# A change to a kernel

A Trainium2 kernel in Tile for eight cores. Each change is traced through the code before it is run; then its result is given, and at the end why.

## The reference

~~~python
import numpy as np
import jax
import jax.numpy as jnp
def _softmax(x, axis=-1):
    return jax.nn.softmax(x, axis=axis)
def _gelu(x):
    return jax.nn.gelu(x, approximate=True)
def _silu(x):
    return jax.nn.silu(x)
def _sigmoid(x):
    return jax.nn.sigmoid(x)
def _layernorm(x, axis=-1, eps=1e-05):
    m = jnp.mean(x, axis=axis, keepdims=True)
    v = jnp.var(x, axis=axis, keepdims=True)
    return (x - m) / jnp.sqrt(v + eps)
def _scatter_add(tgt, idx, src, axis=0):
    return tgt.at[idx].add(src)
def _segment_sum(src, seg, n):
    return jax.ops.segment_sum(src, seg, n)
kernel_name = 'mk_rec_standalone_d1_rec_r8_b4fa67'
def setup_float32(seed: int=0):
    np.random.seed(seed)
    _w = jnp.asarray
    def _rec_inputs():
        import jax
        import jax.numpy as jnp
        _rk = jax.random.key(0)
        r_x = -9.29491e-05 + 1.00016 * jax.random.normal(jax.random.fold_in(_rk, 1), (2048, 39, 64), jnp.float32)
        return r_x
    r_x = _rec_inputs()
    def _L0_rec_setup():
        import jax, jax.numpy as jnp
        import numpy as np
        key = jax.random.key(0)
        ks = jax.random.split(key, 4)
        B, F, D, A = (256, 39, 64, 64)
        x = jax.random.normal(ks[0], (B, F, D), dtype=jnp.float32)
        W_w = jax.random.normal(ks[1], (D, A), dtype=jnp.float32) * (1.0 / np.sqrt(D))
        b_w = jnp.zeros((A,), dtype=jnp.float32)
        W_h = jax.random.normal(ks[2], (A,), dtype=jnp.float32) * (1.0 / np.sqrt(A))
        b_h = jnp.zeros((1,), dtype=jnp.float32)
        W_p = jax.random.normal(ks[3], (D, 1), dtype=jnp.float32) * (1.0 / np.sqrt(D))
        b_p = jnp.zeros((1,), dtype=jnp.float32)
        return {'x': x, 'W_w': W_w, 'b_w': b_w, 'W_h': W_h, 'b_h': b_h, 'W_p': W_p, 'b_p': b_p}
    _L0_rec_all = _L0_rec_setup()
    _L0_rec_in = {k: v for k, v in _L0_rec_all.items() if k in ('W_w', 'b_w', 'W_h', 'b_h', 'W_p', 'b_p')}
    del _L0_rec_all
    return {'r_x': r_x, 'L0_rec_W_w': _L0_rec_in['W_w'], 'L0_rec_b_w': _L0_rec_in['b_w'], 'L0_rec_W_h': _L0_rec_in['W_h'], 'L0_rec_b_h': _L0_rec_in['b_h'], 'L0_rec_W_p': _L0_rec_in['W_p'], 'L0_rec_b_p': _L0_rec_in['b_p']}
def reference_float32(r_x, L0_rec_W_w, L0_rec_b_w, L0_rec_W_h, L0_rec_b_h, L0_rec_W_p, L0_rec_b_p):
    import jax
    import jax.numpy as jnp
    def _L0_rec_ref(x, W_w, b_w, W_h, b_h, W_p, b_p):
        import jax, jax.numpy as jnp
        import numpy as np
        B, F, D = x.shape
        row, col = np.triu_indices(F, k=1)
        ip = x[:, row, :] * x[:, col, :]
        hidden = jax.nn.relu(jnp.einsum('bpd,da->bpa', ip, W_w) + b_w)
        logits = jnp.einsum('bpa,a->bp', hidden, W_h) + b_h[0]
        a = jax.nn.softmax(logits, axis=1)[:, :, None]
        pooled = jnp.sum(a * ip, axis=1)
        return pooled @ W_p + b_p
    y = _L0_rec_ref(r_x, L0_rec_W_w, L0_rec_b_w, L0_rec_W_h, L0_rec_b_h, L0_rec_W_p, L0_rec_b_p)
    return y
_drawn_inputs = setup_float32
def setup_float32(seed=0):
    import zlib
    import numpy as np
    out = dict(_drawn_inputs(seed))
    spreads = {'L0_rec_b_w': (0.0, 0.1)}
    factors = {}
    for name, (base, spread) in spreads.items():
        noise = np.random.default_rng([zlib.crc32(name.encode()), seed]).standard_normal(out[name].shape)
        drawn = base * np.exp(spread * noise) if base else spread * noise
        out[name] = jnp.asarray(drawn.astype(out[name].dtype))
    for name, factor in factors.items():
        out[name] = (out[name] * factor).astype(out[name].dtype)
    return out
def setup_inputs():
    return {k: jnp.asarray(v).astype(jnp.bfloat16) for k, v in setup_float32(0).items()}
def reference(**inputs):
    out = reference_float32(**{k: v.astype(jnp.float32) for k, v in inputs.items()})
    return jax.tree.map(lambda v: v.astype(jnp.bfloat16), out)
~~~

## The kernel

This version passes the check below.

~~~python
import numpy as np
import concourse.bass as bass
from concourse import mybir
from concourse.masks import make_identity
BF = mybir.dt.bfloat16
F32 = mybir.dt.float32
AF = mybir.ActivationFunctionType
ALU = mybir.AluOpType
AX = mybir.AxisListType
F = 39
D = 64
S = 128
ROW = F
NP = 741
UP = 8
NU = (NP + UP - 1) // UP
TU = 3
TP = UP * TU
NT = (NP + TP - 1) // TP
NB = 10
NH = 8
SEGU = 32
FX = 58
def input_shard_spec():
    return {"r_x": (("core_a", "core_b", "hbm"), None, None)}
def unit_pairs(u):
    return u * UP, min(NP, u * UP + UP)
def tile_pieces(t):
    a, b = t * TP, min(NP, t * TP + TP)
    out = []
    while a < b:
        e = min(b, (a // ROW + 1) * ROW)
        out.append((a, e))
        a = e
    return out
def plan():
    ops = []
    LAT = 260
    seg_of = lambda u: u // SEGU
    nseg = (NU + SEGU - 1) // SEGU
    free = dict(PE=3000, ACT=3000, DVE=3000, POOL=3000)
    tile_eng = {}
    piece_done = {}
    ip_ready = [None] * NU
    dve_q, pool_q = [], []
    next_dve, pool_cur = 0, None
    main_next = 0
    bufs = dict(A0=0, A1=0, D=0)
    relu_q = dict(ACT=[], DVE=[])
    relu_done = {}
    g_todo, lg_todo = [], []
    g_done_t, lg_done_t = [None] * NU, [None] * NU
    seg_cnt = [0] * nseg
    seg_need = [2 * len([u for u in range(NU) if seg_of(u) == s]) for s in range(nseg)]
    seg_open_t = [0] + [None] * (nseg - 1)
    seg_pe_done = [None] * nseg
    evac = {}
    misc = dict(ACT=[], DVE=[])
    tile_units = lambda t: [u for u in range(t * TU, min(NU, t * TU + TU))]
    def tile_free(t):
        if t < NB:
            return True
        return all(g_done_t[u] is not None for u in tile_units(t - NB))
    def ip_cost(eng, n):
        return (66 + 64 * n) / 0.96 if eng == "DVE" else 128 * n * 1.96 + 90
    def finish_tile_piece(t, a, e, when):
        for p in range(a, e):
            piece_done[p] = when + LAT
        for u in tile_units(t):
            if ip_ready[u] is None:
                x, y = unit_pairs(u)
                if all(p in piece_done for p in range(x, y)):
                    ip_ready[u] = max(piece_done[p] for p in range(x, y))
    state = dict(dve_pieces=[], pool_pieces=[], assigned=0)
    assigned = set()
    def lookahead(t):
        n = 0
        u = main_next
        while u < NU and ip_ready[u] is not None and ip_ready[u] <= t + 300:
            n += 1
            u += 1
        return n
    def maybe_seg_done(s, when):
        if seg_cnt[s] == seg_need[s]:
            seg_pe_done[s] = when + LAT
            if s < nseg - 1:
                def mk(bank):
                    def cb(w):
                        evac[(s, bank)] = w
                        if (s, 0) in evac and (s, 1) in evac:
                            r = max(evac[(s, 0)], evac[(s, 1)]) + LAT
                            seg_open_t[s + 1] = r
                            def after_max(w2):
                                def after_exp(w3, h):
                                    misc["DVE"].append((w3 + LAT, ("ttr", s, h), 420, None, 5))
                                for h in (0, 1):
                                    misc["ACT"].append((w2 + LAT, ("exp", s, h), 420, (lambda h: (lambda w3: after_exp(w3, h)))(h), 5))
                            misc["DVE"].append((r, ("max", s), 850, after_max, 5))
                    return cb
                misc["ACT"].append((seg_pe_done[s], ("evac", s, 0), 500, mk(0), 0))
                misc["DVE"].append((seg_pe_done[s], ("evac", s, 1), 620, mk(1), 0))
    t = 3000
    while True:
        done = main_next == NU and not g_todo and not lg_todo and all(x is not None for x in lg_done_t) and not misc["ACT"] and not misc["DVE"]
        if done:
            break
        assert t < 400000, "planner stuck"
        if free["POOL"] <= t:
            if not state["pool_pieces"]:
                base = max(next_dve, main_next // TU)
                cand = None
                for k in range(max(base + 2, 2), min(NT, base + 8)):
                    if k not in assigned and tile_free(k):
                        cand = k
                        break
                if cand is not None and cand < NT - 2:
                    assigned.add(cand)
                    tile_eng[cand] = "POOL"
                    state["pool_pieces"] = [(cand, a, e) for a, e in tile_pieces(cand)]
            if state["pool_pieces"]:
                k, a, e = state["pool_pieces"].pop(0)
                d = ip_cost("POOL", e - a)
                ops.append((t, "POOL", ("ip", k, a, e)))
                free["POOL"] = t + d
                finish_tile_piece(k, a, e, t + d)
        if free["ACT"] <= t:
            pick = None
            for i, m in enumerate(misc["ACT"]):
                if m[0] <= t:
                    pick = i
                    break
            if pick is not None:
                m = misc["ACT"].pop(pick)
                ops.append((t, "ACT", m[1]))
                free["ACT"] = t + m[2]
                if m[3]:
                    m[3](t + m[2])
            elif relu_q["ACT"] and relu_q["ACT"][0][0] <= t:
                r, u, b = relu_q["ACT"].pop(0)
                n = unit_pairs(u)[1] - unit_pairs(u)[0]
                d = (173 + 128 * n) / 1.2
                ops.append((t, "ACT", ("relu", u, b)))
                free["ACT"] = t + d
                bufs[b] = t + d + LAT
                relu_done[u] = t + d + LAT
                lg_todo.append(u)
        if free["DVE"] <= t:
            pick = None
            for i, m in enumerate(misc["DVE"]):
                if m[0] <= t and (m[4] == 0 or lookahead(t) >= 2):
                    pick = i
                    break
            la = lookahead(t)
            can_ip = bool(state["dve_pieces"])
            if not can_ip:
                k = next_dve
                while k in assigned:
                    k += 1
                if k < NT and tile_free(k):
                    can_ip = True
            relu_ok = relu_q["DVE"] and relu_q["DVE"][0][0] <= t
            if pick is not None:
                m = misc["DVE"].pop(pick)
                ops.append((t, "DVE", m[1]))
                free["DVE"] = t + m[2]
                if m[3]:
                    m[3](t + m[2])
            elif relu_ok and (la >= 2 or not can_ip):
                r, u, b = relu_q["DVE"].pop(0)
                n = unit_pairs(u)[1] - unit_pairs(u)[0]
                d = (120 + 128 * n) / 0.96
                ops.append((t, "DVE", ("relu", u, b)))
                free["DVE"] = t + d
                bufs[b] = t + d + LAT
                relu_done[u] = t + d + LAT
                lg_todo.append(u)
            elif can_ip and la < 9:
                if not state["dve_pieces"]:
                    while next_dve in assigned:
                        next_dve += 1
                    assigned.add(next_dve)
                    tile_eng[next_dve] = "DVE"
                    state["dve_pieces"] = [(next_dve, a, e) for a, e in tile_pieces(next_dve)]
                k, a, e = state["dve_pieces"].pop(0)
                d = ip_cost("DVE", e - a)
                ops.append((t, "DVE", ("ip", k, a, e)))
                free["DVE"] = t + d
                finish_tile_piece(k, a, e, t + d)
        if free["PE"] <= t:
            did = False
            u = main_next
            if u < NU and ip_ready[u] is not None and ip_ready[u] <= t:
                b = None
                if bufs["A0"] is not None and bufs["A0"] <= t:
                    b = "A0"
                elif bufs["A1"] is not None and bufs["A1"] <= t:
                    b = "A1"
                elif bufs["D"] is not None and bufs["D"] <= t and u < NU - 2:
                    b = "D"
                if b is not None:
                    ops.append((t, "PE", ("main", u, b)))
                    free["PE"] = t + 290
                    bufs[b] = None
                    relu_q["DVE" if b == "D" else "ACT"].append((t + 290 + LAT, u, b))
                    main_next += 1
                    g_todo.append(u)
                    did = True
            if not did:
                for q, kind, dn in ((lg_todo, "lg", lg_done_t), (g_todo, "g", g_done_t)):
                    for u in q:
                        s = seg_of(u)
                        if seg_open_t[s] is None or seg_open_t[s] > t:
                            continue
                        if kind == "lg" and relu_done[u] > t:
                            continue
                        n = unit_pairs(u)[1] - unit_pairs(u)[0]
                        d = n * 27
                        ops.append((t, "PE", (kind, u)))
                        free["PE"] = t + d
                        dn[u] = t + d
                        q.remove(u)
                        seg_cnt[s] += 1
                        maybe_seg_done(s, t + d)
                        did = True
                        break
                    if did:
                        break
        t += 20
    return ops, t
def kernel(tc, ins, outs):
    nc = tc.nc
    x, Ww, bw = ins["r_x"], ins["L0_rec_W_w"], ins["L0_rec_b_w"]
    Wh, Wp, bp = ins["L0_rec_W_h"], ins["L0_rec_W_p"], ins["L0_rec_b_p"]
    nseg = (NU + SEGU - 1) // SEGU
    ops, _ = plan()
    with tc.sbuf_pool(name="sb", bufs=1) as sb, tc.psum_pool(name="ps", bufs=1) as ps:
        xs = sb.tile([S, 2, F, D], BF, name="xs")
        xT = sb.tile([128, FX, S], BF, name="xT")
        ident = sb.tile([128, 128], BF, name="ident")
        identf = sb.tile([128, 128], F32, name="identf")
        ww = sb.tile([128, D], BF, name="ww")
        whp = sb.tile([128, 2], BF, name="whp")
        b16 = sb.tile([128, 1], BF, name="b16")
        bias = sb.tile([128, 1], F32, name="bias")
        bp16 = sb.tile([128, 1], BF, name="bp16")
        bpf = sb.tile([128, 1], F32, name="bpf")
        ipt = [sb.tile([128, TP * S], BF, name=f"ip{k}") for k in range(NB)]
        hid = [sb.tile([128, UP * S], BF, name=f"hid{k}") for k in range(NH)]
        SEGP = SEGU * UP
        lg = [sb.tile([128, 2, 2, SEGP], F32, name=f"lg{k}") for k in range(nseg - 1)]
        E = sb.tile([128, 2, SEGP], F32, name="E")
        scr = sb.tile([128, 2, SEGP], F32, name="scr")
        nm = sb.tile([128, nseg, 2], F32, name="nm")
        sm = sb.tile([128, nseg, 2], F32, name="sm")
        num = sb.tile([128, nseg, 2], F32, name="num")
        PB = {k: ps.tile([128, UP * S], F32, name=f"P{k}") for k in ("A0", "A1", "D")}
        R = [ps.tile([128, 512], F32, name=f"R{k}") for k in (0, 1)]
        xv = x[:, :, :].rearrange("(h s) f d -> s h f d", s=S)
        groups = [(0, 13), (13, 26), (26, 39)]
        nc.sync.dma_start(out=xs[:, :, 0:13, :], in_=xv[:, :, 0:13, :])
        nc.scalar.dma_start(out=xs[:, :, 13:26, :], in_=xv[:, :, 13:26, :])
        nc.sync.dma_start(out=xs[:, :, 26:39, :], in_=xv[:, :, 26:39, :])
        for b in (0, 64):
            nc.gpsimd.dma_start(out=ww[b:b + 64, :], in_=Ww[:, :])
            nc.gpsimd.dma_start(out=whp[b:b + 64, 0:1], in_=Wh[:].rearrange("(a o) -> a o", o=1))
            nc.gpsimd.dma_start(out=whp[b:b + 64, 1:2], in_=Wp[:, :])
            nc.gpsimd.dma_start(out=b16[b:b + 64, :], in_=bw[:].rearrange("(a o) -> a o", o=1))
        nc.gpsimd.dma_start(out=bp16[0:2, :], in_=bp[:].rearrange("(a o) -> a o", o=1).to_broadcast([2, 1]))
        make_identity(nc, ident[:])
        make_identity(nc, identf[:])
        nc.vector.tensor_copy(bias[:], b16[:])
        nc.vector.tensor_copy(bpf[0:2, :], bp16[0:2, :])
        slots = [(PB["A0"], 0), (PB["A0"], 8), (PB["A1"], 0), (PB["A1"], 8), (PB["D"], 0)]
        for k, (P, off) in enumerate(slots):
            f0, f1 = 8 * k, min(F, 8 * k + 8)
            pv = P[:].bitcast(BF).rearrange("p (f s) -> p f s", s=S)
            for f in range(f0, f1):
                for h in (0, 1):
                    nc.tensor.transpose(pv[64 * h:64 * h + 64, off + f - f0, :], xs[:, h, f, :], ident[:])
            src = pv[:, off:off + f1 - f0, :]
            (nc.vector.tensor_copy if k % 2 == 0 else nc.scalar.copy)(xT[:, f0:f1, :], src)
        nc.sync.dma_start(out=xT[:, F:FX, :], in_=xT[:, 0:FX - F, :])
        def lgview(base, h, c0, nch):
            raise NotImplementedError
        def emit(eng, op):
            kind = op[0]
            if kind == "ip":
                _, k, a, e = op
                dl = a // ROW + 1
                i0, n = a % ROW, e - a
                o = (a - k * TP) * S
                en = nc.vector if eng == "DVE" else nc.gpsimd
                en.tensor_tensor(
                    ipt[k % NB][:, o:o + n * S],
                    xT[:, i0:i0 + n, :].rearrange("p f s -> p (f s)"),
                    xT[:, i0 + dl:i0 + dl + n, :].rearrange("p f s -> p (f s)"),
                    ALU.mult,
                )
            elif kind == "main":
                _, u, b = op
                a, e = unit_pairs(u)
                src = ipt[(u // TU) % NB]
                for q in range(2):
                    n = min(4, e - a - 4 * q)
                    if n <= 0:
                        continue
                    o = (u % TU) * UP * S + q * 512
                    for half in (0, 1):
                        rt = 64 * half
                        lo = 64 * (half ^ q)
                        for c in (0, 32):
                            nc.tensor.matmul(
                                PB[b][lo + c:lo + c + 32, q * 512:q * 512 + n * S],
                                ww[rt:rt + 64, c:c + 32],
                                src[rt:rt + 64, o:o + n * S],
                                start=True, stop=True,
                            )
            elif kind == "relu":
                _, u, b = op
                n = unit_pairs(u)[1] - unit_pairs(u)[0]
                parts = [(0, n * S, 128)]
                dst, src = hid[u % NH], PB[b]
                if eng == "ACT":
                    nc.scalar.activation(dst[:, 0:n * S], src[:, 0:n * S], AF.Relu, bias=bias[:])
                else:
                    nc.vector.tensor_scalar(dst[:, 0:n * S], src[:, 0:n * S], bias[:], 0.0, ALU.add, ALU.max)
            elif kind in ("lg", "g"):
                _, u = op
                a, e = unit_pairs(u)
                base = a - (u // SEGU) * SEGP
                for p in range(e - a):
                    for rt in (0, 1):
                        for j in range(4):
                            if kind == "lg":
                                w = hid[u % NH][64 * rt:64 * rt + 64, p * S + 32 * j:p * S + 32 * j + 32]
                                col = base + p
                            else:
                                o = (u % TU) * UP * S + p * S + 32 * j
                                w = ipt[(u // TU) % NB][64 * rt:64 * rt + 64, o:o + 32]
                                col = SEGP + base + p
                            nc.tensor.matmul(
                                R[rt][32 * j:32 * j + 32, col:col + 1], w,
                                whp[64 * rt:64 * rt + 64, (0 if kind == "lg" else 1):(1 if kind == "lg" else 2)],
                                start=True, stop=True,
                            )
            elif kind == "evac":
                _, s, bank = op
                en = nc.scalar.copy if eng == "ACT" else nc.vector.tensor_copy
                en(lg[s][:, bank, :, :].rearrange("p k n -> p (k n)"), R[bank][:])
            elif kind == "max":
                _, s = op
                v = lg[s][:, :, 0, :].rearrange("p b (m q k) -> p b m q k", q=2, k=4)
                for h in (0, 1):
                    nc.vector.tensor_tensor(scr[:, h, 0:128].rearrange("p (m k) -> p m k", k=4), v[:, h, :, 0, :], v[:, 1 - h, :, 1, :], ALU.max)
                nc.vector.tensor_reduce(nm[:, s, :], scr[:, :, 0:128], AX.X, ALU.max, negate=True)
            elif kind == "exp":
                _, s, h = op
                src = half_view(lg[s], h)
                nc.scalar.activation(E[:, h, :].rearrange("p (m q k) -> p m q k", q=2, k=4), src, AF.Exp, bias=nm[:, s, h:h + 1], accum_out=sm[:, s, h:h + 1])
            elif kind == "ttr":
                _, s, h = op
                nc.vector.tensor_tensor_reduce(scr[:, h, :], E[:, h, :], lg[s][:, h, 1, :], 1.0, 0.0, ALU.mult, ALU.add, num[:, s, h:h + 1])
            else:
                raise AssertionError(op)
        def half_view(t, h):
            v = t[:, h, 0, :].rearrange("p (m q k) -> p m q k", q=2, k=4)
            o = t[:, 1 - h, 0, :].rearrange("p (m q k) -> p m q k", q=2, k=4)
            ap = [list(z) for z in v.ap]
            bank = o.offset - v.offset
            ap[2][0] = ap[2][0] + bank
            return bass.AP(tensor=v.tensor, offset=v.offset, ap=ap)
        with tc.manual_schedule(engines={mybir.EngineType.PE, mybir.EngineType.Activation, mybir.EngineType.DVE, mybir.EngineType.Pool}):
            for _, eng, op in ops:
                emit(eng, op)
            s = nseg - 1
            n0 = NP - s * SEGP
            ncp = (n0 + 7) // 8 * 8
            ll = sb.tile([128, 2, 2, SEGP], F32, name="ll")
            nc.vector.memset(ll[:, :, 0, n0:ncp], -3.0e38)
            nc.vector.memset(ll[:, :, 1, n0:ncp], 0.0)
            for k in (0, 1):
                en = nc.scalar.copy if k == 0 else nc.vector.tensor_copy
                en(ll[:, k, :, 0:n0], R[k][:].rearrange("p (t n) -> p t n", t=2)[:, :, 0:n0])
            v = ll[:, :, 0, 0:ncp].rearrange("p b (m q k) -> p b m q k", q=2, k=4)
            for h in (0, 1):
                nc.vector.tensor_tensor(scr[:, h, 0:ncp // 2].rearrange("p (m k) -> p m k", k=4), v[:, h, :, 0, :], v[:, 1 - h, :, 1, :], ALU.max)
            nc.vector.tensor_reduce(nm[:, s, :], scr[:, :, 0:ncp // 2], AX.X, ALU.max, negate=True)
            for h in (0, 1):
                hv = half_view(ll, h)[:, 0:ncp // 8, :, :]
                nc.scalar.activation(E[:, h, 0:ncp].rearrange("p (m q k) -> p m q k", q=2, k=4), hv, AF.Exp, bias=nm[:, s, h:h + 1], accum_out=sm[:, s, h:h + 1])
                nc.vector.tensor_tensor_reduce(scr[:, h, 0:ncp], E[:, h, 0:ncp], ll[:, h, 1, 0:ncp], 1.0, 0.0, ALU.mult, ALU.add, num[:, s, h:h + 1])
            nmm = sb.tile([128, 2], F32, name="nmm")
            wgt = sb.tile([128, nseg, 2], F32, name="wgt")
            tot = sb.tile([128, 2, 2], F32, name="tot")
            rec = sb.tile([128, 2], F32, name="rec")
            y = sb.tile([128, 2], F32, name="y")
            nc.vector.tensor_reduce(nmm[:], nm[:].rearrange("p s h -> p h s"), AX.X, ALU.min)
            for h in (0, 1):
                nc.scalar.activation(wgt[:, :, h], nm[:, :, h], AF.Exp, bias=nmm[:, h:h + 1], scale=-1.0)
            for q, src in ((0, sm), (1, num)):
                nc.vector.tensor_mul(src[:], src[:], wgt[:])
                nc.vector.tensor_reduce(tot[:, q, :], src[:].rearrange("p s h -> p h s"), AX.X, ALU.add)
            nc.vector.reciprocal(rec[:], tot[:, 0, :])
            nc.vector.tensor_mul(y[:], tot[:, 1, :], rec[:])
            yT = PB["A0"][0:2, 0:128]
            nc.tensor.transpose(yT, y[:], identf[:])
            mine = sb.tile([2, S], BF, name="mine")
            every = sb.tile([2, 8, S], BF, name="every")
            nc.vector.tensor_scalar(mine[:], yT, bpf[0:2, :], None, ALU.add)
        with tc.collective(replica_groups=[list(range(8))], shared_outs=[every[:]], sems=1) as cc:
            (recv,) = cc.sems
            cc.remote_dma_broadcast_einops(every[:], mine[:], remote_sem=recv, repeat="R p f -> S p R f")
            cc.wait_inc(recv, 16, acquire=[every[:]])
        nc.sync.dma_start(out=outs[0][:, :].rearrange("(r h s) o -> h r (s o)", r=8, h=2), in_=every[:])
~~~

## The check

Each version is built for the chip and then run in the instruction-level simulator with its race detector on. The run must end, and the outputs must be finite and agree with the reference within bounds. A version can fail by a data race, a semaphore race, a deadlock, NaN or inf, wrong values, a read of memory that it has not written, or a refusal by the build. The simulator fills memory that was never written with NaN and refuses most reads of bytes that still belong to an earlier tile. Tile gives a tile its slot at its first write; tiles of one tag take their slots in the order in which the code first writes them, while other ready work may be reordered; a deadlock over slots is found when the kernel is built. The race detector takes semaphore waits and drains, with what follows from them, as order. Queue order serves between TensorE's matmuls and transposes, except in the row-tile case below; on another engine it does not order a compute instruction's write after an earlier compute instruction's read, whatever the distance. It also counts as data races, when nothing orders them, two engines on one PSUM bank and 32-partition quadrant, reads included; two matmuls from different row tiles of one tiling mode into one bank and quadrant; and two Pool instructions in which different Q7 cores both read or both write the same 16 partitions, the cores being counted from each operand's start partition. A wait on an engine's compute instruction covers its earlier compute instructions. Most reads of SBUF or PSUM bytes last written under another tensor's name are refused, padding included.

## Change 1, to the kernel above

~~~diff
--- before.py
+++ after.py
@@ -20,6 +20,7 @@
 NB = 10
 NH = 8
 SEGU = 32
+NSEG = (NU + SEGU - 1) // SEGU
 FX = 58
 def input_shard_spec():
     return {"r_x": (("core_a", "core_b", "hbm"), None, None)}
@@ -35,195 +36,131 @@
     return out
 def plan():
     ops = []
-    LAT = 260
-    seg_of = lambda u: u // SEGU
-    nseg = (NU + SEGU - 1) // SEGU
-    free = dict(PE=3000, ACT=3000, DVE=3000, POOL=3000)
-    tile_eng = {}
-    piece_done = {}
-    ip_ready = [None] * NU
-    dve_q, pool_q = [], []
-    next_dve, pool_cur = 0, None
-    main_next = 0
+    LAT = 220
+    T0 = 3000
+    free = dict(PE=T0, ACT=T0, DVE=T0, POOL=T0)
+    piece_done, ip_ready = {}, [None] * NU
     bufs = dict(A0=0, A1=0, D=0)
     relu_q = dict(ACT=[], DVE=[])
-    relu_done = {}
-    g_todo, lg_todo = [], []
-    g_done_t, lg_done_t = [None] * NU, [None] * NU
-    seg_cnt = [0] * nseg
-    seg_need = [2 * len([u for u in range(NU) if seg_of(u) == s]) for s in range(nseg)]
-    seg_open_t = [0] + [None] * (nseg - 1)
-    seg_pe_done = [None] * nseg
-    evac = {}
-    misc = dict(ACT=[], DVE=[])
-    tile_units = lambda t: [u for u in range(t * TU, min(NU, t * TU + TU))]
-    def tile_free(t):
-        if t < NB:
-            return True
-        return all(g_done_t[u] is not None for u in tile_units(t - NB))
+    relu_done, lg_todo, lg_done = {}, [], [None] * NU
+    units_of_seg = [[u for u in range(NU) if u // SEGU == s] for s in range(NSEG)]
+    seg_left = [len(z) for z in units_of_seg]
+    seg_open = [0] + [None] * (NSEG - 1)
+    misc = dict(ACT=[], DVE=[], PE=[])
+    pieces = dict(DVE=[], POOL=[])
+    assigned = set()
+    st = dict(main=0, segs=0)
+    tile_units = lambda t: range(t * TU, min(NU, t * TU + TU))
+    def tile_free(k):
+        return k < NB or all(lg_done[u] is not None for u in tile_units(k - NB))
     def ip_cost(eng, n):
         return (66 + 64 * n) / 0.96 if eng == "DVE" else 128 * n * 1.96 + 90
-    def finish_tile_piece(t, a, e, when):
+    def run_piece(eng, t):
+        k, a, e = pieces[eng].pop(0)
+        d = ip_cost(eng, e - a)
+        ops.append((t, eng, ("ip", k, a, e)))
+        free[eng] = t + d
         for p in range(a, e):
-            piece_done[p] = when + LAT
-        for u in tile_units(t):
-            if ip_ready[u] is None:
-                x, y = unit_pairs(u)
-                if all(p in piece_done for p in range(x, y)):
-                    ip_ready[u] = max(piece_done[p] for p in range(x, y))
-    state = dict(dve_pieces=[], pool_pieces=[], assigned=0)
-    assigned = set()
+            piece_done[p] = t + d + LAT
+        for u in tile_units(k):
+            x, y = unit_pairs(u)
+            if ip_ready[u] is None and all(p in piece_done for p in range(x, y)):
+                ip_ready[u] = max(piece_done[p] for p in range(x, y))
     def lookahead(t):
-        n = 0
-        u = main_next
+        u = st["main"]
         while u < NU and ip_ready[u] is not None and ip_ready[u] <= t + 300:
-            n += 1
             u += 1
-        return n
-    def maybe_seg_done(s, when):
-        if seg_cnt[s] == seg_need[s]:
-            seg_pe_done[s] = when + LAT
-            if s < nseg - 1:
-                def mk(bank):
-                    def cb(w):
-                        evac[(s, bank)] = w
-                        if (s, 0) in evac and (s, 1) in evac:
-                            r = max(evac[(s, 0)], evac[(s, 1)]) + LAT
-                            seg_open_t[s + 1] = r
-                            def after_max(w2):
-                                def after_exp(w3, h):
-                                    misc["DVE"].append((w3 + LAT, ("ttr", s, h), 420, None, 5))
-                                for h in (0, 1):
-                                    misc["ACT"].append((w2 + LAT, ("exp", s, h), 420, (lambda h: (lambda w3: after_exp(w3, h)))(h), 5))
-                            misc["DVE"].append((r, ("max", s), 850, after_max, 5))
-                    return cb
-                misc["ACT"].append((seg_pe_done[s], ("evac", s, 0), 500, mk(0), 0))
-                misc["DVE"].append((seg_pe_done[s], ("evac", s, 1), 620, mk(1), 0))
-    t = 3000
-    while True:
-        done = main_next == NU and not g_todo and not lg_todo and all(x is not None for x in lg_done_t) and not misc["ACT"] and not misc["DVE"]
-        if done:
-            break
+        return u - st["main"]
+    def close_segment(s, when):
+        left = dict(ev=2, ttr=2)
+        last = s == NSEG - 1
+        def ev(w):
+            left["ev"] -= 1
+            if left["ev"] == 0:
+                misc["PE"].append((w + LAT, ("tr", s), 1500, tr))
+        def tr(w):
+            for h in (0, 1):
+                misc["DVE"].append((w + LAT, ("max", s, h), 340, (lambda h: lambda w2: misc["ACT"].append((w2 + LAT, ("exp", s, h), 520, ex(h))))(h)))
+        def ex(h):
+            return lambda w3: misc["DVE"].append((w3 + LAT, ("ttr", s, h), 420, tt))
+        def tt(w):
+            left["ttr"] -= 1
+            if left["ttr"] == 0:
+                st["segs"] += 1
+                if not last:
+                    seg_open[s + 1] = w + LAT
+        misc["ACT"].append((when + LAT, ("evac", s, 0), 480, ev))
+        misc["DVE"].append((when + LAT, ("evac", s, 1), 600, ev))
+    def run_misc(eng, t):
+        for i, m in enumerate(misc[eng]):
+            if m[0] <= t:
+                misc[eng].pop(i)
+                ops.append((t, eng, m[1]))
+                free[eng] = t + m[2]
+                m[3](t + m[2])
+                return True
+        return False
+    def run_relu(eng, t):
+        _, u, b = relu_q[eng].pop(0)
+        n = unit_pairs(u)[1] - unit_pairs(u)[0]
+        d = (173 + 128 * n) / 1.2 if eng == "ACT" else (120 + 128 * n) / 0.96
+        ops.append((t, eng, ("relu", u, b)))
+        free[eng] = t + d
+        bufs[b] = t + d + LAT
+        relu_done[u] = t + d + LAT
+        lg_todo.append(u)
+    t = T0
+    while st["segs"] < NSEG:
         assert t < 400000, "planner stuck"
         if free["POOL"] <= t:
-            if not state["pool_pieces"]:
-                base = max(next_dve, main_next // TU)
-                cand = None
-                for k in range(max(base + 2, 2), min(NT, base + 8)):
+            if not pieces["POOL"]:
+                base = max(min(k for k in range(NT + 99) if k not in assigned), st["main"] // TU)
+                for k in range(max(base + 2, 2), min(NT - 1, base + 7)):
                     if k not in assigned and tile_free(k):
-                        cand = k
+                        assigned.add(k)
+                        pieces["POOL"] = [(k, a, e) for a, e in tile_pieces(k)]
                         break
-                if cand is not None and cand < NT - 2:
-                    assigned.add(cand)
-                    tile_eng[cand] = "POOL"
-                    state["pool_pieces"] = [(cand, a, e) for a, e in tile_pieces(cand)]
-            if state["pool_pieces"]:
-                k, a, e = state["pool_pieces"].pop(0)
-                d = ip_cost("POOL", e - a)
-                ops.append((t, "POOL", ("ip", k, a, e)))
-                free["POOL"] = t + d
-                finish_tile_piece(k, a, e, t + d)
-        if free["ACT"] <= t:
-            pick = None
-            for i, m in enumerate(misc["ACT"]):
-                if m[0] <= t:
-                    pick = i
-                    break
-            if pick is not None:
-                m = misc["ACT"].pop(pick)
-                ops.append((t, "ACT", m[1]))
-                free["ACT"] = t + m[2]
-                if m[3]:
-                    m[3](t + m[2])
-            elif relu_q["ACT"] and relu_q["ACT"][0][0] <= t:
-                r, u, b = relu_q["ACT"].pop(0)
-                n = unit_pairs(u)[1] - unit_pairs(u)[0]
-                d = (173 + 128 * n) / 1.2
-                ops.append((t, "ACT", ("relu", u, b)))
-                free["ACT"] = t + d
-                bufs[b] = t + d + LAT
-                relu_done[u] = t + d + LAT
-                lg_todo.append(u)
-        if free["DVE"] <= t:
-            pick = None
-            for i, m in enumerate(misc["DVE"]):
-                if m[0] <= t and (m[4] == 0 or lookahead(t) >= 2):
-                    pick = i
-                    break
+            if pieces["POOL"]:
+                run_piece("POOL", t)
+        if free["ACT"] <= t and not run_misc("ACT", t):
+            if relu_q["ACT"] and relu_q["ACT"][0][0] <= t:
+                run_relu("ACT", t)
+        if free["DVE"] <= t and not run_misc("DVE", t):
             la = lookahead(t)
-            can_ip = bool(state["dve_pieces"])
-            if not can_ip:
-                k = next_dve
-                while k in assigned:
-                    k += 1
-                if k < NT and tile_free(k):
-                    can_ip = True
-            relu_ok = relu_q["DVE"] and relu_q["DVE"][0][0] <= t
-            if pick is not None:
-                m = misc["DVE"].pop(pick)
-                ops.append((t, "DVE", m[1]))
-                free["DVE"] = t + m[2]
-                if m[3]:
-                    m[3](t + m[2])
-            elif relu_ok and (la >= 2 or not can_ip):
-                r, u, b = relu_q["DVE"].pop(0)
-                n = unit_pairs(u)[1] - unit_pairs(u)[0]
-                d = (120 + 128 * n) / 0.96
-                ops.append((t, "DVE", ("relu", u, b)))
-                free["DVE"] = t + d
-                bufs[b] = t + d + LAT
-                relu_done[u] = t + d + LAT
-                lg_todo.append(u)
-            elif can_ip and la < 9:
-                if not state["dve_pieces"]:
-                    while next_dve in assigned:
-                        next_dve += 1
-                    assigned.add(next_dve)
-                    tile_eng[next_dve] = "DVE"
-                    state["dve_pieces"] = [(next_dve, a, e) for a, e in tile_pieces(next_dve)]
-                k, a, e = state["dve_pieces"].pop(0)
-                d = ip_cost("DVE", e - a)
-                ops.append((t, "DVE", ("ip", k, a, e)))
-                free["DVE"] = t + d
-                finish_tile_piece(k, a, e, t + d)
+            if not pieces["DVE"]:
+                k = min(k for k in range(NT + 99) if k not in assigned)
+                if k < NT and tile_free(k) and la < 9:
+                    assigned.add(k)
+                    pieces["DVE"] = [(k, a, e) for a, e in tile_pieces(k)]
+            if relu_q["DVE"] and relu_q["DVE"][0][0] <= t and (la >= 2 or not pieces["DVE"]):
+                run_relu("DVE", t)
+            elif pieces["DVE"]:
+                run_piece("DVE", t)
         if free["PE"] <= t:
-            did = False
-            u = main_next
+            u = st["main"]
+            b = None
             if u < NU and ip_ready[u] is not None and ip_ready[u] <= t:
-                b = None
-                if bufs["A0"] is not None and bufs["A0"] <= t:
-                    b = "A0"
-                elif bufs["A1"] is not None and bufs["A1"] <= t:
-                    b = "A1"
-                elif bufs["D"] is not None and bufs["D"] <= t and u < NU - 2:
-                    b = "D"
-                if b is not None:
-                    ops.append((t, "PE", ("main", u, b)))
-                    free["PE"] = t + 290
-                    bufs[b] = None
-                    relu_q["DVE" if b == "D" else "ACT"].append((t + 290 + LAT, u, b))
-                    main_next += 1
-                    g_todo.append(u)
-                    did = True
-            if not did:
-                for q, kind, dn in ((lg_todo, "lg", lg_done_t), (g_todo, "g", g_done_t)):
-                    for u in q:
-                        s = seg_of(u)
-                        if seg_open_t[s] is None or seg_open_t[s] > t:
-                            continue
-                        if kind == "lg" and relu_done[u] > t:
-                            continue
-                        n = unit_pairs(u)[1] - unit_pairs(u)[0]
-                        d = n * 27
-                        ops.append((t, "PE", (kind, u)))
-                        free["PE"] = t + d
-                        dn[u] = t + d
-                        q.remove(u)
-                        seg_cnt[s] += 1
-                        maybe_seg_done(s, t + d)
-                        did = True
+                for c in ("A0", "A1", "D"):
+                    if bufs[c] is not None and bufs[c] <= t and (c != "D" or u < NU - 2):
+                        b = c
                         break
-                    if did:
+            if b is not None:
+                ops.append((t, "PE", ("main", u, b)))
+                free["PE"] = t + 290
+                bufs[b] = None
+                relu_q["DVE" if b == "D" else "ACT"].append((t + 290 + LAT, u, b))
+                st["main"] += 1
+            elif not run_misc("PE", t):
+                for u in lg_todo:
+                    s = u // SEGU
+                    if seg_open[s] is not None and seg_open[s] <= t and relu_done[u] <= t:
+                        ops.append((t, "PE", ("lgg", u)))
+                        free["PE"] = t + 290
+                        lg_done[u] = t + 290
+                        lg_todo.remove(u)
+                        seg_left[s] -= 1
+                        if seg_left[s] == 0:
+                            close_segment(s, t + 290)
                         break
         t += 20
     return ops, t
@@ -231,7 +168,6 @@
     nc = tc.nc
     x, Ww, bw = ins["r_x"], ins["L0_rec_W_w"], ins["L0_rec_b_w"]
     Wh, Wp, bp = ins["L0_rec_W_h"], ins["L0_rec_W_p"], ins["L0_rec_b_p"]
-    nseg = (NU + SEGU - 1) // SEGU
     ops, _ = plan()
     with tc.sbuf_pool(name="sb", bufs=1) as sb, tc.psum_pool(name="ps", bufs=1) as ps:
         xs = sb.tile([S, 2, F, D], BF, name="xs")
@@ -240,36 +176,33 @@
         identf = sb.tile([128, 128], F32, name="identf")
         ww = sb.tile([128, D], BF, name="ww")
         whp = sb.tile([128, 2], BF, name="whp")
+        hot = sb.tile([128, 2, 64], BF, name="hot")
         b16 = sb.tile([128, 1], BF, name="b16")
         bias = sb.tile([128, 1], F32, name="bias")
         bp16 = sb.tile([128, 1], BF, name="bp16")
         bpf = sb.tile([128, 1], F32, name="bpf")
         ipt = [sb.tile([128, TP * S], BF, name=f"ip{k}") for k in range(NB)]
         hid = [sb.tile([128, UP * S], BF, name=f"hid{k}") for k in range(NH)]
-        SEGP = SEGU * UP
-        lg = [sb.tile([128, 2, 2, SEGP], F32, name=f"lg{k}") for k in range(nseg - 1)]
-        E = sb.tile([128, 2, SEGP], F32, name="E")
-        scr = sb.tile([128, 2, SEGP], F32, name="scr")
-        nm = sb.tile([128, nseg, 2], F32, name="nm")
-        sm = sb.tile([128, nseg, 2], F32, name="sm")
-        num = sb.tile([128, nseg, 2], F32, name="num")
+        rs = sb.tile([128, 2, 512], F32, name="rs")
+        E = sb.tile([128, 2, 256], F32, name="E")
+        scr = sb.tile([128, 2, 256], F32, name="scr")
+        nm = sb.tile([128, NSEG, 2], F32, name="nm")
+        sm = sb.tile([128, NSEG, 2], F32, name="sm")
+        num = sb.tile([128, NSEG, 2], F32, name="num")
         PB = {k: ps.tile([128, UP * S], F32, name=f"P{k}") for k in ("A0", "A1", "D")}
-        R = [ps.tile([128, 512], F32, name=f"R{k}") for k in (0, 1)]
+        R = ps.tile([128, 2, 512], F32, name="R")
         xv = x[:, :, :].rearrange("(h s) f d -> s h f d", s=S)
-        groups = [(0, 13), (13, 26), (26, 39)]
-        nc.sync.dma_start(out=xs[:, :, 0:13, :], in_=xv[:, :, 0:13, :])
-        nc.scalar.dma_start(out=xs[:, :, 13:26, :], in_=xv[:, :, 13:26, :])
-        nc.sync.dma_start(out=xs[:, :, 26:39, :], in_=xv[:, :, 26:39, :])
+        make_identity(nc, ident[:])
+        nc.sync.dma_start(out=xs[:, :, 0:8, :], in_=xv[:, :, 0:8, :])
+        nc.scalar.dma_start(out=xs[:, :, 8:24, :], in_=xv[:, :, 8:24, :])
+        nc.sync.dma_start(out=xs[:, :, 24:39, :], in_=xv[:, :, 24:39, :])
         for b in (0, 64):
-            nc.gpsimd.dma_start(out=ww[b:b + 64, :], in_=Ww[:, :])
+            nc.sync.dma_start(out=ww[b:b + 64, :], in_=Ww[:, :])
+            nc.gpsimd.dma_start(out=b16[b:b + 64, :], in_=bw[:].rearrange("(a o) -> a o", o=1))
             nc.gpsimd.dma_start(out=whp[b:b + 64, 0:1], in_=Wh[:].rearrange("(a o) -> a o", o=1))
             nc.gpsimd.dma_start(out=whp[b:b + 64, 1:2], in_=Wp[:, :])
-            nc.gpsimd.dma_start(out=b16[b:b + 64, :], in_=bw[:].rearrange("(a o) -> a o", o=1))
         nc.gpsimd.dma_start(out=bp16[0:2, :], in_=bp[:].rearrange("(a o) -> a o", o=1).to_broadcast([2, 1]))
-        make_identity(nc, ident[:])
-        make_identity(nc, identf[:])
-        nc.vector.tensor_copy(bias[:], b16[:])
-        nc.vector.tensor_copy(bpf[0:2, :], bp16[0:2, :])
+        nc.vector.memset(hot[:], 0.0)
         slots = [(PB["A0"], 0), (PB["A0"], 8), (PB["A1"], 0), (PB["A1"], 8), (PB["D"], 0)]
         for k, (P, off) in enumerate(slots):
             f0, f1 = 8 * k, min(F, 8 * k + 8)
@@ -280,8 +213,21 @@
             src = pv[:, off:off + f1 - f0, :]
             (nc.vector.tensor_copy if k % 2 == 0 else nc.scalar.copy)(xT[:, f0:f1, :], src)
         nc.sync.dma_start(out=xT[:, F:FX, :], in_=xT[:, 0:FX - F, :])
-        def lgview(base, h, c0, nch):
-            raise NotImplementedError
+        nc.vector.tensor_copy(bias[:], b16[:])
+        nc.vector.tensor_copy(hot[:, :, 31], whp[:])
+        nc.vector.tensor_copy(bpf[0:2, :], bp16[0:2, :])
+        make_identity(nc, identf[:])
+        order = [op[1] for _, _, op in ops if op[0] == "lgg"]
+        seg_first = {s: min(i for i, u in enumerate(order) if u // SEGU == s) for s in range(NSEG)}
+        seg_last = {s: max(i for i, u in enumerate(order) if u // SEGU == s) for s in range(NSEG)}
+        pos = {u: i for i, u in enumerate(order)}
+        def half_logits(h, nk):
+            v = R[:, h, :].rearrange("p (k n) -> p k n", n=128)
+            e, o = v[:, :, 0:nk], R[:, 1 - h, :].rearrange("p (k n) -> p k n", n=128)[:, :, 32:32 + nk]
+            ap = [list(z) for z in e.ap]
+            return bass.AP(tensor=e.tensor, offset=e.offset, ap=[ap[0], [o.offset - e.offset, 2]] + ap[1:])
+        def half_g(h):
+            return R[:, h, :].rearrange("p (k n) -> p k n", n=128)[:, :, 64:128]
         def emit(eng, op):
             kind = op[0]
             if kind == "ip":
@@ -302,12 +248,9 @@
                 src = ipt[(u // TU) % NB]
                 for q in range(2):
                     n = min(4, e - a - 4 * q)
-                    if n <= 0:
-                        continue
                     o = (u % TU) * UP * S + q * 512
                     for half in (0, 1):
-                        rt = 64 * half
-                        lo = 64 * (half ^ q)
+                        rt, lo = 64 * half, 64 * (half ^ q)
                         for c in (0, 32):
                             nc.tensor.matmul(
                                 PB[b][lo + c:lo + c + 32, q * 512:q * 512 + n * S],
@@ -317,80 +260,59 @@
                             )
             elif kind == "relu":
                 _, u, b = op
-                n = unit_pairs(u)[1] - unit_pairs(u)[0]
-                parts = [(0, n * S, 128)]
+                n = (unit_pairs(u)[1] - unit_pairs(u)[0]) * S
                 dst, src = hid[u % NH], PB[b]
                 if eng == "ACT":
-                    nc.scalar.activation(dst[:, 0:n * S], src[:, 0:n * S], AF.Relu, bias=bias[:])
+                    nc.scalar.activation(dst[:, 0:n], src[:, 0:n], AF.Relu, bias=bias[:])
                 else:
-                    nc.vector.tensor_scalar(dst[:, 0:n * S], src[:, 0:n * S], bias[:], 0.0, ALU.add, ALU.max)
-            elif kind in ("lg", "g"):
+                    nc.vector.tensor_scalar(dst[:, 0:n], src[:, 0:n], bias[:], 0.0, ALU.add, ALU.max)
+            elif kind == "lgg":
                 _, u = op
                 a, e = unit_pairs(u)
-                base = a - (u // SEGU) * SEGP
-                for p in range(e - a):
-                    for rt in (0, 1):
-                        for j in range(4):
-                            if kind == "lg":
-                                w = hid[u % NH][64 * rt:64 * rt + 64, p * S + 32 * j:p * S + 32 * j + 32]
-                                col = base + p
-                            else:
-                                o = (u % TU) * UP * S + p * S + 32 * j
-                                w = ipt[(u // TU) % NB][64 * rt:64 * rt + 64, o:o + 32]
-                                col = SEGP + base + p
+                s, k = u // SEGU, u % SEGU
+                for q in range(2):
+                    n = min(4, e - a - 4 * q) * S
+                    for w, src, o in ((0, hid[u % NH], q * 512), (1, ipt[(u // TU) % NB], (u % TU) * UP * S + q * 512)):
+                        ct = 64 * w + 32 * q
+                        for rt in (0, 1):
                             nc.tensor.matmul(
-                                R[rt][32 * j:32 * j + 32, col:col + 1], w,
-                                whp[64 * rt:64 * rt + 64, (0 if kind == "lg" else 1):(1 if kind == "lg" else 2)],
-                                start=True, stop=True,
+                                R[ct:ct + 32, rt, 0:n],
+                                hot[64 * rt:64 * rt + 64, w, 31 - k:63 - k],
+                                src[64 * rt:64 * rt + 64, o:o + n],
+                                start=pos[u] == seg_first[s], stop=pos[u] == seg_last[s],
                             )
             elif kind == "evac":
                 _, s, bank = op
-                en = nc.scalar.copy if eng == "ACT" else nc.vector.tensor_copy
-                en(lg[s][:, bank, :, :].rearrange("p k n -> p (k n)"), R[bank][:])
-            elif kind == "max":
-                _, s = op
-                v = lg[s][:, :, 0, :].rearrange("p b (m q k) -> p b m q k", q=2, k=4)
-                for h in (0, 1):
-                    nc.vector.tensor_tensor(scr[:, h, 0:128].rearrange("p (m k) -> p m k", k=4), v[:, h, :, 0, :], v[:, 1 - h, :, 1, :], ALU.max)
-                nc.vector.tensor_reduce(nm[:, s, :], scr[:, :, 0:128], AX.X, ALU.max, negate=True)
-            elif kind == "exp":
+                (nc.scalar.copy if eng == "ACT" else nc.vector.tensor_copy)(rs[:, bank, :], R[:, bank, :])
+            elif kind == "tr":
+                for bank in (0, 1):
+                    for k in range(4):
+                        nc.tensor.transpose(R[:, bank, 128 * k:128 * k + 128], rs[:, bank, 128 * k:128 * k + 128], identf[:])
+            else:
                 _, s, h = op
-                src = half_view(lg[s], h)
-                nc.scalar.activation(E[:, h, :].rearrange("p (m q k) -> p m q k", q=2, k=4), src, AF.Exp, bias=nm[:, s, h:h + 1], accum_out=sm[:, s, h:h + 1])
-            elif kind == "ttr":
-                _, s, h = op
-                nc.vector.tensor_tensor_reduce(scr[:, h, :], E[:, h, :], lg[s][:, h, 1, :], 1.0, 0.0, ALU.mult, ALU.add, num[:, s, h:h + 1])
-            else:
-                raise AssertionError(op)
-        def half_view(t, h):
-            v = t[:, h, 0, :].rearrange("p (m q k) -> p m q k", q=2, k=4)
-            o = t[:, 1 - h, 0, :].rearrange("p (m q k) -> p m q k", q=2, k=4)
-            ap = [list(z) for z in v.ap]
-            bank = o.offset - v.offset
-            ap[2][0] = ap[2][0] + bank
-            return bass.AP(tensor=v.tensor, offset=v.offset, ap=ap)
-        with tc.manual_schedule(engines={mybir.EngineType.PE, mybir.EngineType.Activation, mybir.EngineType.DVE, mybir.EngineType.Pool}):
+                nk = min(SEGU, NU - s * SEGU)
+                if kind == "max":
+                    if s == NSEG - 1 and h == 0:
+                        n1 = NP - (NU - 1) * UP - 4
+                        for bank in (0, 1):
+                            v = R[:, bank, :].rearrange("p (k n) -> p k n", n=128)
+                            nc.vector.memset(v[:, n1:4, 32 + nk - 1], -3.0e38)
+                    nc.vector.tensor_reduce(nm[:, s, h:h + 1], half_logits(h, nk), AX.XYZ, ALU.max, negate=True)
+                elif kind == "exp":
+                    dst = E[:, h, :].rearrange("p (k q n) -> p q k n", q=2, k=4)[:, :, :, 0:nk]
+                    nc.scalar.activation(dst, half_logits(h, nk), AF.Exp, bias=nm[:, s, h:h + 1], accum_out=sm[:, s, h:h + 1])
+                elif kind == "ttr":
+                    src = E[:, h, :].rearrange("p (k n) -> p k n", k=4)
+                    dst = scr[:, h, :].rearrange("p (k n) -> p k n", k=4)
+                    nc.vector.tensor_tensor_reduce(dst, src, half_g(h), 1.0, 0.0, ALU.mult, ALU.add, num[:, s, h:h + 1])
+                else:
+                    raise AssertionError(op)
+        ET = mybir.EngineType
+        with tc.manual_schedule(engines={ET.PE, ET.Activation, ET.DVE, ET.Pool}):
             for _, eng, op in ops:
                 emit(eng, op)
-            s = nseg - 1
-            n0 = NP - s * SEGP
-            ncp = (n0 + 7) // 8 * 8
-            ll = sb.tile([128, 2, 2, SEGP], F32, name="ll")
-            nc.vector.memset(ll[:, :, 0, n0:ncp], -3.0e38)
-            nc.vector.memset(ll[:, :, 1, n0:ncp], 0.0)
-            for k in (0, 1):
-                en = nc.scalar.copy if k == 0 else nc.vector.tensor_copy
-                en(ll[:, k, :, 0:n0], R[k][:].rearrange("p (t n) -> p t n", t=2)[:, :, 0:n0])
-            v = ll[:, :, 0, 0:ncp].rearrange("p b (m q k) -> p b m q k", q=2, k=4)
-            for h in (0, 1):
-                nc.vector.tensor_tensor(scr[:, h, 0:ncp // 2].rearrange("p (m k) -> p m k", k=4), v[:, h, :, 0, :], v[:, 1 - h, :, 1, :], ALU.max)
-            nc.vector.tensor_reduce(nm[:, s, :], scr[:, :, 0:ncp // 2], AX.X, ALU.max, negate=True)
-            for h in (0, 1):
-                hv = half_view(ll, h)[:, 0:ncp // 8, :, :]
-                nc.scalar.activation(E[:, h, 0:ncp].rearrange("p (m q k) -> p m q k", q=2, k=4), hv, AF.Exp, bias=nm[:, s, h:h + 1], accum_out=sm[:, s, h:h + 1])
-                nc.vector.tensor_tensor_reduce(scr[:, h, 0:ncp], E[:, h, 0:ncp], ll[:, h, 1, 0:ncp], 1.0, 0.0, ALU.mult, ALU.add, num[:, s, h:h + 1])
             nmm = sb.tile([128, 2], F32, name="nmm")
-            wgt = sb.tile([128, nseg, 2], F32, name="wgt")
+            wgt = sb.tile([128, NSEG, 2], F32, name="wgt")
             tot = sb.tile([128, 2, 2], F32, name="tot")
             rec = sb.tile([128, 2], F32, name="rec")
             y = sb.tile([128, 2], F32, name="y")
~~~

### Trace

1. The hunks in order:
   - `NSEG` becomes a module constant (93 units, 3 segments).
   - The planner is rewritten. `lg` and `g` merge into `lgg`, and segment closing becomes evac, `tr`, `max`, `exp`, `ttr`, all before `seg_open[s + 1]`.
   - `hot` [128,2,64] and `rs` are added; `lg` and `ll` go. `R` becomes one two-bank tile.
   - DMAs, identities and constant copies are reordered.
   - `half_logits` and `half_g` view `R`. Logits accumulate through a one-hot column.
   - The special last-segment tail is removed; the final merge stays.

2. One-hot columns. `hot` is zeroed by `nc.vector.memset(hot[:], 0.0)`, and column 31 is filled from `whp` by a [128,2] copy. The slice `31 - k:63 - k` has 32 columns with the non-zero at index k. For k=0 it is 31:63, for k=31 it is 0:32, for k=28 it is 3:35, all inside 64. Output row `ct + k` receives the unit's row and the other 31 rows add zero.

3. Accumulation flags. Do the four groups of one bank clear each other? `ct = 64 * w + 32 * q` gives 0, 32, 64 and 96, one quadrant each, and `rt` picks the bank. The Trainium skill's PSUM page makes a `first_mm` clear reach one bank by the quadrants written, so the groups are disjoint. The first unit of a segment in `order` is a full one (n=512), so all 32 by 512 words are overwritten. Unit 92 (5 pairs) has n=128 at q=1 and adds to columns 0:128 only. Row tile 0 writes only bank 0 and row tile 64 only bank 1, which keeps row tiles out of one bank.

4. Transpose layout. `rs` is fully written by the two evacs. After `tr`, `R[s, bank, 128k + 64w + 32q + unit]` holds the value. `main` places half at `64 * (half ^ q)`, so logits of half h lie in bank h at q=0 and bank 1-h at q=1. `half_logits` has steps 544 for h=0 and -480 for h=1, matching columns 0:nk and 32:32+nk. `half_g` takes bank h, columns 64:128. E is ordered (k q n) with n=32, so its (k n) view with n=64 lines up with `half_g`.

5. Last segment. nk=29 and n1=741-736-4=1. The memset covers k=1..3 at column 32+28=60 in both banks, exactly unit 92's absent pairs. `max` h=0 is appended before h=1, so the memset precedes both reductions. E columns 29..31 keep finite segment-1 values, and `half_g` there is zero because no unit wrote those rows. The product adds zero, and `accum_out` does not include them.

6. Operands. `ttr` has one PSUM input and one in SBUF; the memset writes F32; transposes take F32 in and out; views have at most three free dims. PSUM is 3 tiles of 2 banks plus `R` with 2, which makes 8. SBUF shrinks. `bias`, `bpf` and `identf` are written before the scheduled block reads them.

7. PSUM sharing. `exp` h=0 on ScalarE and `max` h=1 on VectorE read the same banks. Both accesses are of the one tensor `R`, and Tile serialises same-bank pairs of two engines within a tensor. The evacs use separate banks, and the next segment's first matmul is emitted after `ttr`.

8. Reuse of `ipt`. `tile_free(k)` asks for `lg_done` of every unit in tile k-10, and `lgg` is the last reader of that tile. Closed by that line.

9. Reuse of `hid`. `dst, src = hid[u % NH], PB[b]` with NH=8 lets `relu` of u+8 overwrite what `lgg` of u reads. What keeps `relu(u+8)` later in the emission? `run_relu` checks only the queue, and `main` checks only `bufs` and `ip_ready`. Nothing looks at `lg_done` for u-8. Tile orders accesses as emitted, so an early `relu(40)` would be seen as the last writer before `lgg(32)`, and `lgg(32)` would use unit 40's hidden values without any race report.

10. Can the backlog get that long? `lgg` of 32 needs `seg_open[1]`, which now waits for both `ttr`. Summing the planner's own costs from the last `lgg` of segment 0:
    - LAT 220, evac 600 plus a VectorE wait, LAT, `tr` 1500, LAT;
    - `max` 340 plus a wait, LAT, two `exp` of 520 in a row, LAT;
    - `ttr` 420, LAT.

    Without waits that is near 5000. Each VectorE wait can be long, since a 24-pair piece costs (66+1536)/0.96=1669 and a relu 1192. A plausible total is 6500 to 7500. Before the change the next segment opened right after the evacs, about 1200 to 1700 later, so 8 slots sufficed there.

11. Relus in that window. One costs (173+1024)/1.2=997 on ScalarE and 1192 on VectorE. ScalarE loses 480+1040 to closing and some to the 1500 for which PE is held by `tr`, leaving about 5. VectorE loses 600+680+840 and also makes products at about 600 per unit, leaving about 2. One or two units of segment 1 are already relu'd when segment 0 closes, because the next relu starts while `lgg(31)` waits out LAT. The total is 8 or 9. Eight (32..39) is harmless; the ninth, unit 40, corrupts `hid[0]`.

12. Does another limit stop the ninth? PSUM buffers free after the relu, not after `lgg`. Ten product tiles hold 30 units, far more than 8. After opening, `lgg` drains at 290 per unit against about 720 per relu, so the danger is at the first units of each segment. It occurs twice, at 32 and 64, and a D-buffer unit postponed by `la >= 2` lets later ScalarE units go ahead. No printed line bounds the backlog.

13. Effect. One clobbered unit gives 8 wrong logits of 741 in every sample. All values stay finite, and the output moves by several per cent.

14. Weighing. The layout, flags, masking and bank order hold. The one fault found is the unguarded 8-slot ring of `hid` against a closure several times longer; whether it overflows depends on a planner timing that comes out on the border at two boundaries. If it does, the result is wrong values. The forecast leans slightly to that.

Verdict before the run: it gives wrong values (chance of passing: 45 in 100).

### Result

The version gave wrong values.

~~~text
AssertionError: relative error 2.552213e-01 > 2e-2
assert 0.25522127344109663 < 0.02
~~~

## Trying a fix

Step 9 found the likely fault. The error 0.25522127344109663 against 0.02, without a race report, fits several `hid[u % NH]` slots overwritten before their `lgg`. Both relu queues should wait for `lg_done[u - NH]`.

~~~diff
--- before.py
+++ after.py
@@ -101,4 +101,9 @@
                 return True
         return False
+    def relu_ok(eng, t):
+        if not relu_q[eng] or relu_q[eng][0][0] > t:
+            return False
+        u = relu_q[eng][0][1]
+        return u < NH or lg_done[u - NH] is not None
     def run_relu(eng, t):
         _, u, b = relu_q[eng].pop(0)
@@ -124,5 +129,5 @@
                 run_piece("POOL", t)
         if free["ACT"] <= t and not run_misc("ACT", t):
-            if relu_q["ACT"] and relu_q["ACT"][0][0] <= t:
+            if relu_ok("ACT", t):
                 run_relu("ACT", t)
         if free["DVE"] <= t and not run_misc("DVE", t):
@@ -133,5 +138,5 @@
                     assigned.add(k)
                     pieces["DVE"] = [(k, a, e) for a, e in tile_pieces(k)]
-            if relu_q["DVE"] and relu_q["DVE"][0][0] <= t and (la >= 2 or not pieces["DVE"]):
+            if relu_ok("DVE", t) and (la >= 2 or not pieces["DVE"]):
                 run_relu("DVE", t)
             elif pieces["DVE"]:
~~~

Each relu is now emitted only after the `lgg` that read its `hid` slot, on both engines. The planner should not get stuck: the lowest unit without a relu heads its queue, and closing a segment needs only lower units. No memory is added. The remaining risk is a second value fault in the accumulation or in the transposed views, hidden by the first, since 0.255 exceeds the several per cent that the trace expected of one unit. Chance of passing: 82 in 100.

The patched version passed the check.

The run confirms that guarding `hid` reuse on both engines is enough for this check; it was not run on a chip. The patch cures the fault: a relu is emitted only after the slot's last reader. It gives up relus beyond eight units ahead of the `lgg` matmuls while a segment closes. A larger `NH` beside the guard would restore that room. Neither engine's guard was tested alone.

## Why change 1 failed

The rule is that conflicting accesses to one tile are ordered as the code emits them, so where the kernel itself rotates over fixed tiles, as with `hid[u % NH]`, a slot's next write must be emitted after its last read; otherwise the reader properly waits for the wrong data and no race appears. The old kernel had the same unguarded eight slots. There the next segment opened after the two evacs, which kept the backlog short; that it stayed within eight rests on its pass.

By the code, a chip would compute the same wrong logits, since the emitted program itself is wrong.

The trace in hindsight. The forecast was right, and by the real cause: step 9 found the missing guard. One detail does not hold. Step 5 says that no unit wrote the rows of columns 29..31, but each full unit's `lgg` writes all 32 rows of its quadrants; those rows are zero because the other columns of `hot` are zero, as step 2 says. Step 13's "several per cent" is an estimate for one unit. How many units were overwritten is not shown, so the larger error measured does not test it.

Step 12's "No printed line bounds the backlog" holds: neither `bufs`, which free after the relu, nor `tile_free`, whose ten tiles hold 30 units, stops a ninth relu.

Steps 10 and 11 rested on estimated VectorE waits rather than a planner run, and so left the count at "8 or 9". The wrong values, gone once the ring is guarded, show that a slot was reused too early at least once; at which point of the schedule is not shown. Units 32 and 40 by name are not confirmed. The patched version leaves the one-hot columns, flags, transposes and masking alone and passes, which supports steps 2 to 7 apart from the detail in step 5.

To carry over. When a change to a hand-written schedule delays the consumers of a rotating buffer, look for the line that stops the producer from reusing a slot before its last reader is emitted; dependency tracking by emission order will not report it.
